# A change to a kernel

A Trainium2 kernel in raw Bass. Each change is traced through the code before it is run; then its result is given, and at the end why.

## The inputs

From the reference program:

~~~python
kernel_name = 'mk_gnn_preln_d4_gnn_r8_9b9afd'
~~~

The reference program's inputs, by name, type and shape:

~~~text
x: float32 [1250, 512]
src: int32 [20000]
dst: int32 [20000]
L0_gnn_W_l: float32 [512, 512]
L0_gnn_b_l: float32 [512]
L0_gnn_W_r: float32 [512, 512]
L0_gnn_gamma: float32 [512]
L0_gnn_beta: float32 [512]
L1_gnn_norm1_g: float32 [512]
L1_gnn_norm1_b: float32 [512]
L1_gnn_norm2_g: float32 [512]
L1_gnn_norm2_b: float32 [512]
L1_gnn_W_conv: float32 [512, 512]
L1_gnn_b_conv: float32 [512]
L1_gnn_Wq: float32 [512, 512]
L1_gnn_Wk: float32 [512, 512]
L1_gnn_Wv: float32 [512, 512]
L1_gnn_Wo: float32 [512, 512]
L1_gnn_proj: float32 [256, 64]
L2_gnn_Ws: float32 [8, 512, 64]
L2_gnn_Wb: float32 [8, 64]
L2_gnn_a_w: float32 [8, 128]
L2_gnn_a_b: float32 [8]
L3_gnn_W: float32 [512, 1536]
~~~

## The kernel

This version passes the check below. Parts that the changes do not touch are left out, as marked.

~~~python
from contextlib import ExitStack
import concourse.bass as bass
from concourse import mybir
ALU = mybir.AluOpType
ACT = mybir.ActivationFunctionType
AX = mybir.AxisListType.X
F32, BF16, F16 = mybir.dt.float32, mybir.dt.bfloat16, mybir.dt.float16
I32, I16 = mybir.dt.int32, mybir.dt.int16
RMAX = bass.bass_isa.ReduceOp.max
N, E, D = 1250, 20000, 512
TILES, ROWS = 10, 125
KD = D // 128
CHUNK = 125
CHUNKS = 4
GROUPS = E // (CHUNKS * CHUNK)
H, DH = 8, 64
VA = DH + 1
NPERF, MPERF = 256, 256
PB = NPERF // 128
# ... lines 20 to 25 left out
HEAD_HALF = 5
LEAD = 16
# ... lines 28 to 34 left out
QUAD = 4
BARRED = 2.0 ** 100
HINT = 2.0 ** -25
FLOOR = -18.0
# ... lines 39 to 44 left out
def block_at(ps, rows, t):
    at = 512 * (t // 4) + ROWS * (t % 4)
# ... lines 47 to 51 left out
def gnn_program(nc, a, out, layers=4):
    ctx = ExitStack()
    with ctx:
# ... lines 55 to 62 left out
        cntT = sb("cntT", [128, TILES, N], I16)
# ... lines 64 to 76 left out
        hint_c = sb("hint_c", [128, 1])
        barred_c = sb("barred_c", [128, 1])
# ... lines 79 to 92 left out
        scl1 = sb("scl1", [128, KD])
        shf1 = sb("shf1", [128, KD])
# ... lines 95 to 114 left out
        fold = sb("fold", [128, DH])
# ... lines 116 to 121 left out
        AW = 31808
        arena = sb("arena", [128, AW])
        def region(off, shape, dt=F32):
            n = 1
            for s in shape:
                n *= s
            words = (n * SIZE[dt] + 3) // 4
            assert off + words <= AW, (off, words)
            v = arena[:, off:off + words]
            if dt != F32:
                v = v.bitcast(dt)
            if len(shape) == 2:
                v = v.rearrange("p (a b) -> p a b", a=shape[0])
            if len(shape) == 3:
                v = v.rearrange("p (a b c) -> p a b c", a=shape[0], b=shape[1])
            if len(shape) == 4:
                v = v.rearrange("p (a b c d) -> p a b c d", a=shape[0], b=shape[1], c=shape[2])
            return v
        h_nm = region(0, [TILES, D])
        hT = region(6250, [KD, N])
        rdeg_b = region(11250, [N])
        pos_b = region(12500, [N])
        h_pair = [region(2560 * i, [TILES, D], F16) for i in range(2)]
        G = 13750
# ... lines 146 to 149 left out
        iota_h = region(G + 3900, [N], F16)
# ... lines 151 to 161 left out
        aggT = region(G, [KD, N])
        yT = region(G + 5000, [KD, N])
# ... lines 164 to 166 left out
        cntT_16 = [region(G + 14750 + 625 * i, [N], F16) for i in range(2)]
        oT = region(G + 16800, [KD, NPERF])
# ... lines 169 to 172 left out
        attnT = region(G + 1024, [KD, NPERF])
        sq = region(G + 4096, [2, KD * NPERF])
        kf = region(G + 4096, [H, PB * MPERF])
        qkT = region(G + 8192, [2, KD * NPERF])
        qfT = region(G + 10300, [H, PB * NPERF])
        v_perf = region(G + 16800, [PB, H, VA])
# ... lines 179 to 197 stand in the diff
        hT3 = region(5120, [KD, N])
        w_k, w_q, w_v = [region(10120 + 2048 * i, [KD, D]) for i in range(3)]
# ... lines 200 to 209 stand in the diff
        psS = [small[:, 0:512], small[:, 512:1024]]
        def shift_ps(h):
            return psW[1][0:3 * TILES, 1024:1024 + ROWS] if h == 0 else small[0:3 * TILES, 384:384 + ROWS]
        turned_a = psW[1][0:ROWS, 0:1024].rearrange("p (b c) -> p b c", b=2)[:, :, 0:4 * ROWS].rearrange("p b (c i) -> p b c i", i=ROWS)
# ... lines 214 to 219 left out
        def acc_view(ps):
            return ps[0:ROWS, 0:1024].rearrange("p (u c) -> p u c", u=2)[:, :, 0:HEAD_HALF * VA].rearrange(
                "p u (t d) -> p u t d", d=VA)
        names = """ident_set w_gat_in sel_set x_in edges_in vec_in w_in wv_in wo_in edges_f32 edges_turned
# ... lines 224 to 226 left out
            x_plus_h h1_made h_split cT_wide cT_used lo_wide lo_made lo_used agg_full agg_read w_turned
# ... lines 228 to 230 left out
            atT_out o_full o_out conv_full conv_out wx_full wx_out wa_made c_full
            c_out rows_full rows_out rows_kept cols_turned cols_out gat_w_in ln_made none_made hi_made lo_made2 bb0_in bb1_in
            tb0_in tb1_in max2_made shift_made shift_turned shift_row shift_kept shift_lo_in shift_hi_in masked2
            relu2_made z2_made exp2_made used2 acc2_full acc2_out turned2 ones_set acc_read proj3_full proj3_1 proj3_out v3_full v3_hi v3_out
            stack0_set stack1_set w_maxed w_spread fit_set log_set score3_full score3_read max3_made exp3_made turned3a turned3b
            hi3a hi3b lo3a lo3b pv3_full o3_out folded3 waits_taken var_ready root_out dve_done stored phase_done pool_done""".split()
        S = {n: sem(n) for n in names}
# ... lines 238 to 248 left out
        def after(eng, signal, count):
            if not isinstance(count, int) or count > 0:
                eng.wait_ge(S[signal], count)
        def split_cols(eng, done, dst, rest, src):
            part = [dst[:, i, :] if len(dst.shape) == 3 else dst[:, :, i, :] for i in range(3)]
            done(eng.tensor_copy(part[0], src))
            done(eng.tensor_tensor(rest, src, part[0], ALU.subtract))
            done(eng.tensor_copy(part[1], rest))
            return eng.tensor_tensor(part[2], rest, part[1], ALU.subtract)
# ... lines 258 to 260 left out
        def _(sp):
# ... lines 262 to 273 left out
            for r in range(2):
                sp.dma_start(proj_nat[:, :, DH * r:DH * r + DH],
# ... lines 276 to 279 left out
            sp.dma_start(w_b, a["L1_gnn_Wk"].rearrange(rows, p=128)).then_inc(S["w_in"], 16)
            sp.dma_start(wv, a["L1_gnn_Wv"].rearrange(rows, p=128)).then_inc(S["wv_in"], 16)
            sp.dma_start(wo, a["L1_gnn_Wo"].rearrange(rows, p=128)).then_inc(S["wo_in"], 16)
            phase_end(sp, 3)
# ... lines 284 to 290 stand in the diff
            phase_end(sp, 4)
            def sources_in(h):
                sp.dma_start(b_bc[h % 2], rows_kept[H + h, :].partition_broadcast(128)).then_inc(S[f"bb{h % 2}_in"], 16)
            def targets_in(h):
                sp.dma_start(t_bc[h % 2], rows_kept[h, :].partition_broadcast(128)).then_inc(S[f"tb{h % 2}_in"], 16)
            def shift_in(h, signal, lo, hi):
                parts3 = shift_kept[h, :].rearrange("(r i) -> r i", r=3)
                sp.dma_start(ln_hi[ROWS:128, lo:hi, :], parts3.unsqueeze(1).to_broadcast([3, hi - lo, N])).then_inc(S[signal], 16)
            sp.wait_ge(S["rows_out"], 1)
            sp.dma_start(rows_kept, tb_rows[0:2 * H, :]).then_inc(S["rows_kept"], 16)
            sp.wait_ge(S["rows_kept"], 16)
            sources_in(0)
            sp.wait_ge(S["wx_out"], TILES)
            targets_in(0)
            sources_in(1)
            targets_in(1)
            for h in range(H):
                sp.wait_ge(S["shift_row"], h + 1)
                sp.dma_start(shift_kept[h, :].rearrange("(q c) -> q c", c=ROWS), w_row[:, :]).then_inc(S["shift_kept"], 16)
                sp.wait_ge(S["shift_kept"], 16 * (h + 1))
                if h >= 1:
                    sp.wait_ge(S["masked2"], TILES * (h - 1) + HEAD_HALF)
                shift_in(h, "shift_lo_in", 0, HEAD_HALF)
                if 1 <= h < H - 1:
                    sp.wait_ge(S["relu2_made"], TILES * h)
                    targets_in(h + 1)
                if h + 2 < H:
                    sp.wait_ge(S["max2_made"], TILES * (h + 1))
                    sources_in(h + 2)
                if h >= 1:
                    sp.wait_ge(S["masked2"], TILES * h)
                shift_in(h, "shift_hi_in", HEAD_HALF, TILES)
# ... lines 323 to 327 left out
            def stack(h):
                g, b, own = h // 2, h % 2, slice(DH * (h % 2), DH * (h % 2) + DH)
                for dst, src in ((q_both[b][0:DH, :], q_hi), (q_both[b][DH:128, :], q_lo), (k_both[b][0:DH, :], k_hi),
                                 (k_both[b][DH:128, :], k_hi), (k_rest[b][0:DH, :], k_lo)):
                    sp.dma_start(dst, src[own, g, :]).then_inc(S[f"stack{b}_set"], 16)
# ... lines 333 to 342 left out
            for n, part in ((18, slice(0, D - DH)), (20, slice(D - DH, D))):
                sp.wait_ge(S["acc_read"], H + n)
                sp.dma_start(rows_out[:, :, part], x_nm[0:ROWS, :, part]).then_inc(S["stored"], 16)
# ... lines 346 to 348 left out
        def _(pool):
# ... lines 350 to 354 left out
            pool.memset(bar_c[:, :], BARRED).then_inc(S["bars_set"], 1)
# ... lines 356 to 381 left out
            for t in range(TILES):
                pool.wait_ge(S["h_made"], t + 1)
                pool.tensor_tensor(x_nm[0:ROWS, t, :], x_nm[0:ROWS, t, :], h32[t % RING][0:ROWS, :], ALU.add).then_inc(S["x_plus_h"], 1)
# ... lines 385 to 390 left out
            pool.memset(v_gat[0:ROWS, :, :, DH], 1.0).then_inc(S["ones_set"], 1)
# ... lines 392 to 407 left out
        def _(act):
            def copy(dst, src, **k):
                return act.activation(dst, src, ACT.Copy, **k)
            for n in range(2 * KD):
                act.wait_ge(S["w_turned"], n + 1)
                w = (w_a, w_b)[n // KD]
                copy(w[:, n % KD, :], psW[n % 2][:, 512 * (n // 2 % 3):512 * (n // 2 % 3) + 512]).then_inc(S["w_turn_read"], 1)
            def turned_counts(t, r):
# ... lines 416 to 419 left out
                copy(cntT[0:ROWS, lo:hi, t * ROWS:(t + 1) * ROWS], src).then_inc(S["counts_turn_read"], 1)
            for t in range(TILES):
# ... lines 422 to 426 left out
                copy(cnt_f[t % 3][0:ROWS, :], psW[t % 2][0:ROWS, 0:N], accum_out=deg_col[0:ROWS, t:t + 1]).then_inc(S["counts_f32"], 1)
                if t == 0:
                    act.wait_ge(S["bars_set"], 1)
                act.activation(mask[0:ROWS, t, :], psW[t % 2][0:ROWS, 0:N], ACT.Relu, bias=bar_c[0:ROWS, :], scale=-BARRED).then_inc(S["mask_made"], 1)
# ... lines 431 to 436 left out
            copy(row_sb[:, :], psS[1][0:3 * TILES, 0:ROWS]).then_inc(S["deg_row_out"], 1)
# ... lines 438 to 442 left out
            def scale_y(func):
                for half in range(2):
                    nodes = slice(half * HEAD_HALF * ROWS, (half + 1) * HEAD_HALF * ROWS)
                    for f in range(KD):
                        act.activation(yT[:, f, nodes], yT[:, f, nodes], func, bias=shf[:, f:f + 1],
                                       scale=scl[:, f:f + 1]).then_inc(S["y_scaled"], 1)
# ... lines 449 to 451 left out
            def relu_norm(l):
                take_root(ROWS, TILES)
                act.wait_ge(S["ln_ready"], l + 1)
                for t in range(TILES):
# ... lines 456 to 461 left out
                    act.activation(dst, x_nm[0:ROWS, t, :], ACT.Relu, bias=nbias[0:ROWS, t:t + 1],
                                   scale=rstd[0:ROWS, t:t + 1]).then_inc(S["h_made"], 1)
# ... lines 464 to 467 left out
            def widen(l, big):
                for half in range(2):
                    for j in range(TILES):
# ... lines 471 to 473 left out
                        elif n >= TILES:
                            act.wait_ge(S["agg_full"], 2 * l + half)
                        copy(cntT_16[j % 2][0:ROWS, :], cntT[0:ROWS, j, :]).then_inc(S["cT_wide"], 1)
                    with act.If(big > 0):
                        for j in range(TILES):
                            n = TILES * (2 * l + half) + j
                            if j >= 2:
                                act.wait_ge(S["lo_used"], n - 1)
# ... lines 482 to 487 stand in the diff
            widen(0, big)
            act.wait_ge(S["vec_in"], 16 * 10)
            act.wait_ge(S["x_plus_h"], TILES)
            for f in range(KD):
                act.wait_ge(S["y_full"], f + 1)
                act.activation(yT[:, f, :], psW[f % 2][:, 0:N], ACT.Identity, bias=bl_c[:, f:f + 1]).then_inc(S["y_out"], 1)
# ... lines 494 to 497 left out
            if layers >= 2:
                relu_norm(1)
                take_root(128, KD)
                for r in range(2):
                    act.wait_ge(S["qk_full"], r + 1)
                    act.mul(qkT[:, r, :], psW[r][:, 0:KD * NPERF], DH ** -0.25).then_inc(S["qk_out"], 1)
                act.wait_ge(S["proj_turned"], 1)
                copy(projT[:, :], psW[1][:, 1024:1024 + MPERF]).then_inc(S["proj_out"], 1)
                act.wait_ge(S["kbias_set"], 1)
                for h in range(H):
                    for b in range(PB):
                        e = act.activation(kf[:, h, MPERF * b:MPERF * b + MPERF], head_bank(h)[:, MPERF * b:MPERF * b + MPERF],
                                           ACT.Exp, bias=kbias[:, h, b:b + 1])
                    e.then_inc(S["kf_exp"], 1)
                for h in range(H):
                    act.wait_ge(S["uq_max"], h + 1)
                    for b in range(PB):
                        e = act.activation(qf[:, h, MPERF * b:MPERF * b + MPERF], head_bank(h)[:, MPERF * b:MPERF * b + MPERF],
                                           ACT.Exp, bias=qbias[:, h, b:b + 1])
                    e.then_inc(S["qf_exp"], 1)
                for h in range(H):
                    act.wait_ge(S["qf_turned"], h + 1)
                    copy(qfT[:, h, :], psS[h % 2][:, :]).then_inc(S["qfT_out"], 1)
                act.wait_ge(S["at_turned"], 1)
                copy(attnT.rearrange("p k n -> p (k n)"), psW[0][:, 0:KD * NPERF]).then_inc(S["atT_out"], 1)
                act.wait_ge(S["o_full"], 1)
# ... lines 524 to 547 stand in the diff
                    copy(w_row[:, :], shift_ps(h)).then_inc(S["shift_row"], 1)
                def positive_part(n):
                    h, t = divmod(n, TILES)
                    act.wait_ge(S[f"tb{h % 2}_in"], 16 * (h // 2 + 1))
                    after(act, "used2", n - RINGS + 1)
                    act.activation(ring[n % RINGS][0:ROWS, :], t_bc[h % 2][0:ROWS, :], ACT.Relu, scale=0.8,
                                   bias=b08[0:ROWS, h, t:t + 1]).then_inc(S["relu2_made"], 1)
                def acc_out(h):
                    after(act, "turned2", h)
# ... lines 557 to 571 stand in the diff
                positive_part(0)
                positive_part(1)
                for n in range(H * TILES):
                    h, t = divmod(n, TILES)
# ... lines 576 to 579 left out
                    act.activation(row, row, ACT.Exp, bias=b02[0:ROWS, h, t:t + 1]).then_inc(S["exp2_made"], 1)
# ... lines 581 to 586 left out
            if layers >= 4:
                relu_norm(3)
                for t in range(TILES):
# ... lines 590 to 592 left out
                    act.activation(v_pair[0:ROWS, t, :, 0, :], psS[t % 2][0:ROWS, :].rearrange("p (h d) -> p h d", h=H), ACT.Copy,
                                   scale=fit[0:ROWS, 0:1]).then_inc(S["v3_hi"], 1)
                for n in range(2 * KD):
                    act.wait_ge(S["proj3_full"], n + 1)
                    act.activation((k_hi, q_hi)[n // KD][:, n % KD, :], psW[n % 2][:, 0:N], ACT.Copy,
                                   scale=fit[:, 1 + n // KD:2 + n // KD]).then_inc(S["proj3_1"], 1)
                def upper(n):
                    pair, s = n // 2, n % 2
                    dst = turned[pair % 2][0:ROWS, :, s, :]
                    act.wait_ge(S["turned3a"], n + 1)
                    if s == 0:
                        after(act, "pv3_full", pair - 1)
                    act.mul(dst[:, 0:8, :].rearrange("p (b c) i -> p b c i", b=2), turned_a, UP).then_inc(S["hi3a"], 1)
                    act.wait_ge(S["turned3b"], n + 1)
                    act.mul(dst[:, 8:10, :], turned_b, UP).then_inc(S["hi3b"], 1)
                for n in range(H * TILES + 5):
                    if n >= 6 and n % 2 == 0:
# ... lines 610 to 616 stand in the diff
                        act.wait_ge(S["max3_made"], n + 1)
                        row = row3[n % ROWS3][0:ROWS, :]
                        act.activation(row, row, ACT.Exp, bias=neg_max[0:ROWS, n % TILES:n % TILES + 1], scale=unit[0:ROWS, 0:1],
                                       accum_out=den3[0:ROWS, n:n + 1]).then_inc(S["exp3_made"], 1)
            phase_end(act, 6)
        @block.vector
        def _(dve):
            done = Order(dve, S["dve_done"])
            tt, ts, stt = dve.tensor_tensor, dve.tensor_scalar, dve.scalar_tensor_tensor
# ... lines 626 to 647 left out
            done(ts(tile_hi, tile_lo, float(ROWS), None, ALU.add))
            done(tt(flag[0], largest, tile_lo.unsqueeze(2).to_broadcast(shape), ALU.is_ge))
            done(tt(flag[1], smallest, tile_hi.unsqueeze(2).to_broadcast(shape), ALU.is_lt))
            done(tt(flag[0], flag[0], flag[1], ALU.mult))
            done(tt(flag[1], flag[0], up, ALU.mult))
# ... lines 653 to 688 left out
            def rsqrt(dst, var):
                rows, cols = dst.shape
                ts(var_eps[0:rows, 0:cols], var, EPS, None, ALU.add).then_inc(S["var_ready"], 1)
# ... lines 692 to 694 left out
            def ln_stats(l):
# ... lines 696 to 702 left out
                stt(nbias[0:ROWS, :], mv[0:ROWS, :, 0], -1.0, rstd[0:ROWS, :], ALU.mult, ALU.mult).then_inc(S["ln_ready"], 1)
                for t in range(TILES):
                    dve.wait_ge(S["h_turned"], TILES * l + t + 1)
                    dve.tensor_copy((hT if l < 3 else hT3)[:, :, t * ROWS:(t + 1) * ROWS], psS[t % 2][:, 0:KD * ROWS].rearrange("p (k c) -> p k c", k=KD)).then_inc(S["hT_made"], 1)
                    if l < 2:
                        dve.wait_ge(S["h1_made"], TILES * l + t + 1)
                        stt(h_pair[1][0:ROWS, t, :], h32[t % RING][0:ROWS, :], HS, h_pair[0][0:ROWS, t, :], ALU.mult, ALU.subtract).then_inc(S["h_split"], 1)
            def low_counts(l, half, big):
                with dve.If(big > 0):
                    for j in range(TILES):
                        dve.wait_ge(S["lo_wide"], TILES * (2 * l + half) + j + 1)
                        tt(cntT_16[j % 2][0:ROWS, :], cntT[0:ROWS, j, :], cntT_16[j % 2][0:ROWS, :], ALU.subtract).then_inc(S["lo_made"], 1)
            def bn_over_nodes(src, ready, gamma, beta, s_out, b_out):
# ... lines 716 to 720 left out
                for f in range(KD):
                    s = dve.bn_aggr(bnv[:, f, :], bns[:, f, :, :].rearrange("p c s -> p (c s)"))
                done(s)
                rsqrt(s_out[:, :], bnv[:, :, 1])
# ... lines 725 to 730 stand in the diff
                    tt(x_nm[0:ROWS, t, :], x_nm[0:ROWS, t, :], psS[t % 2][0:ROWS, :], ALU.add).then_inc(S["x_updated"], 1)
                    if t >= 1:
                        dve.wait_ge(S["x_updated"], base + t)
                        x_stats(t - 1)
                dve.wait_ge(S["x_updated"], base + TILES)
            def sums(h, signal, steps):
                dve.wait_ge(S[signal], steps)
                acc = acc_view(small)
                rd = rden[0:ROWS, :]
                rd2 = rd.rearrange("p (u t) -> p u t", u=2)
                done(ts(rd2, acc[:, :, :, DH], TINY, None, ALU.max))
                done(dve.reciprocal(rd, rd))
                done(tt(head_sum[0:ROWS, :, :, :], acc[:, :, :, 0:DH], rd2.unsqueeze(3).to_broadcast([ROWS, 2, HEAD_HALF, DH]), ALU.mult))
                xs = x_nm[0:ROWS, :, :].rearrange("p t (h d) -> p t h d", h=H)[:, :, h, :]
                tt(xs, xs, head_sum[0:ROWS, :, :, :].rearrange("p u t d -> p (u t) d"), ALU.add).then_inc(S["acc_read"], 1)
# ... lines 746 to 748 left out
            done(blocks_out(dve.tensor_copy, pos_b, psW[0], 128))
            done(dve.tensor_reduce(bnd[:, 0, 0:1], pos_b[0:1, :], AX, ALU.max))
            done(ts(bnd[:, 0, 0:1], bnd[:, 0, 0:1], EXACT16, None, ALU.is_gt))
            done(dve.tensor_copy(bounds_i[:, 3 * TILES:3 * TILES + 1], bnd[:, 0, 0:1]))
            phase_end(dve, 1)
            big = has_big_count(dve)
            ln_stats(0)
            done(ts(rdeg_b, pos_b, 1.0, None, ALU.max))
            done(dve.reciprocal(rdeg_b, rdeg_b))
            done(ts(rdeg_b, rdeg_b, 1.0 / HS, None, ALU.mult))
            done(ts(pos_b, pos_b, 1.0, None, ALU.min))
            for k in range(KD):
                if k % 2 == 0:
                    low_counts(0, k // 2, big)
                    dve.wait_ge(S["agg_full"], k // 2 + 1)
                tt(aggT[:, k, :], psW[k % 2][:, 0:N], rdeg_b, ALU.mult).then_inc(S["agg_read"], 1)
            dve.wait_ge(S["vec_in"], 16 * 10)
            bn_over_nodes(yT, lambda f: dve.wait_ge(S["y_out"], f + 1), ga0_c, be0_c, scl, shf).then_inc(S["y_stats"], 1)
# ... lines 767 to 769 left out
            if layers >= 2:
                ln_stats(1)
                bn_over_nodes(hT, lambda f: dve.wait_ge(S["hT_made"], TILES * 2), g1_c, b1_c, scl1, shf1).then_inc(S["bn1_ready"], 1)
                done(dve.memset(v_perf[:, :, :, DH:VA], 1.0))
                dve.wait_ge(S["v_full"], 1)
                for b in range(PB):
                    c = dve.tensor_copy(v_perf[:, b, :, 0:DH], psS[b][:, :].rearrange("p (h d) -> p h d", h=H))
                c.then_inc(S["v_out"], 1)
                dve.wait_ge(S["qk_out"], 2)
                tt(sq, qkT, qkT, ALU.mult).then_inc(S["sq_made"], 1)
# ... lines 780 to 789 left out
                stt(kbias[:, :, :], kdiag[:, :, :], -1.0, kmaxa[:, :].unsqueeze(2).to_broadcast([128, H, PB]),
                    ALU.mult, ALU.subtract).then_inc(S["kbias_set"], 1)
                for h in range(H):
                    dve.wait_ge(S["kf_exp"], h + 1)
                    ts(kf[:, h, :], kf[:, h, :], MPERF ** -0.5, KEPS, ALU.mult, ALU.add).then_inc(S["kf_made"], 1)
                for h in range(H):
                    dve.wait_ge(S["uq_full"], h + 1)
                    done(dve.tensor_reduce(qmax[:, h, :], head_bank(h).rearrange("p (b m) -> p b m", b=PB), AX, ALU.max))
                    stt(qbias[:, h, :], qdiag[:, h, :], -1.0, qmax[:, h, :], ALU.mult, ALU.subtract).then_inc(S["uq_max"], 1)
                for h in range(H):
                    dve.wait_ge(S["qf_exp"], h + 1)
                    ts(qf[:, h, :], qf[:, h, :], MPERF ** -0.5, KEPS, ALU.mult, ALU.add).then_inc(S["qf_made"], 1)
                for h in range(H):
                    dve.wait_ge(S["kv_full"], h + 1)
                    dve.tensor_copy(kv_perf[:, h, :, :], psW[h % 2][:, 0:PB * VA].rearrange("p (b d) -> p b d", b=PB)).then_inc(S["kv_out"], 1)
                for h in range(H):
                    dve.wait_ge(S["at_full"], h + 1)
                    at = psW[h % 2][:, 512:512 + PB * VA].rearrange("p (b d) -> p b d", b=PB)
                    done(ts(pz[:, h, :], at[:, :, DH], KEPS, None, ALU.add))
                    done(dve.reciprocal(pz[:, h, :], pz[:, h, :]))
# ... lines 810 to 824 stand in the diff
                        done(tt(prod, w_gat[:, k, :, :], half, ALU.mult))
# ... lines 826 to 856 stand in the diff
                       ALU.add).then_inc(S["wx_out"], 1)
                def largest_source(q):
                    h, i = divmod(q, TILES)
                    if i == 0:
                        dve.wait_ge(S[f"bb{h % 2}_in"], 16 * (h // 2 + 1))
                        after(dve, "shift_made", h - 1)
                    after(dve, "max2_made", q)
                    take_wait()
# ... lines 865 to 886 stand in the diff
                    dve.wait_ge(S["relu2_made"], n + 1)
                    tt(row, psW[0][0:ROWS, 0:N], row, ALU.add).then_inc(S["z2_made"], 1)
                    if n + LEAD < H * TILES:
                        largest_source(n + LEAD)
                    if n % TILES == 4 and n >= TILES:
                        sums(n // TILES - 1, "turned2", n // TILES)
                    if n >= H * TILES - TILES:
                        t = n - (H - 1) * TILES
                        if t == 0:
                            dve.wait_ge(S["max2_made"], H * TILES)
                        tt(log_tile(t)[0:ROWS, :], ln_hi[0:ROWS, t, :], ln_lo[0:ROWS, t, :], ALU.subtract).then_inc(S["log_set"], 1)
                sums(H - 1, "turned2", H)
                SUM_STEPS = 3
            phase_end(dve, 5)
            if layers >= 4:
                ln_stats(3)
# ... lines 903 to 907 left out
                done(ts(w_all[:, :], w_all[:, :], float(D), LEAST, ALU.mult, ALU.max))
                done(dve.reciprocal(fit[:, :], w_all[:, :]))
                ts(fit[:, :], fit[:, :], TOP16, None, ALU.mult).then_inc(S["fit_set"], 1)
                dve.wait_ge(S["fit_set"], 1)
                done(tt(unit[:, 3:4], fit[:, 1:2], fit[:, 2:3], ALU.mult))
                done(ts(unit[:, 1:2], unit[:, 3:4], DH ** 0.5, None, ALU.mult))
                done(dve.reciprocal(unit[:, 0:1], unit[:, 1:2]))
                done(ts(unit[:, 2:3], unit[:, 0:1], -1.0, None, ALU.mult))
                done(ts(unit[:, 3:4], fit[:, 0:1], UP, None, ALU.mult))
                def scaled_logs(t):
                    dve.wait_ge(S["log_set"], t + 1)
                    return ts(log_tile(t)[0:ROWS, :], log_tile(t)[0:ROWS, :], unit[0:ROWS, 1:2], LOWEST, ALU.mult, ALU.max)
                for t in range(TILES):
                    dve.wait_ge(S["v3_hi"], t + 1)
                    stt(v_pair[0:ROWS, t, :, 1, :], psS[t % 2][0:ROWS, :].rearrange("p (h d) -> p h d", h=H), fit[0:ROWS, 0:1],
                        v_pair[0:ROWS, t, :, 0, :], ALU.mult, ALU.subtract).then_inc(S["v3_out"], 1)
                    scaled_logs(t).then_inc(S["log_set"], 1)
                for n in range(2 * KD):
                    hi, lo = ((k_hi, k_lo), (q_hi, q_lo))[n // KD]
                    dve.wait_ge(S["proj3_1"], n + 1)
                    stt(lo[:, n % KD, :], psW[n % 2][:, 0:N], fit[:, 1 + n // KD:2 + n // KD], hi[:, n % KD, :],
                        ALU.mult, ALU.subtract).then_inc(S["proj3_out"], 1)
                def lower(n):
                    dst = turned[n // 2 % 2][0:ROWS, :, :, :]
# ... lines 932 to 934 left out
                    stt(wide(2 + s), turned_a, UP, wide(s), ALU.mult, ALU.subtract).then_inc(S["lo3a"], 1)
                    dve.wait_ge(S["hi3b"], n + 1)
                    stt(dst[:, 8:10, 2 + s, :], turned_b, UP, dst[:, 8:10, s, :], ALU.mult, ALU.subtract).then_inc(S["lo3b"], 1)
                def add_quad(q):
# ... lines 939 to 942 left out
                    for i in range(QUAD):
                        h, t = divmod(QUAD * q + i, TILES)
                        own = x_nm[0:ROWS, t, DH * h:DH * h + DH]
                        at = 512 + DH * (QUAD * (q % 2) + i)
                        m = stt(own, small[0:ROWS, at:at + DH], den3[0:ROWS, QUAD * q + i:QUAD * q + i + 1], own, ALU.mult, ALU.add)
                    m.then_inc(S["acc_read"], 1)
                dve.wait_ge(S["log_set"], 2 * TILES)
                for n in range(H * TILES + 2):
                    if n < H * TILES:
# ... lines 952 to 955 left out
                        dve.tensor_tensor_reduce(row3[n % ROWS3][0:ROWS, :], psW[0][0:ROWS, 0:N], log_tile(t)[0:ROWS, :], 1.0, LOWEST,
                                                 ALU.add, ALU.max, mcol[0:ROWS, t:t + 1]).then_inc(S["score3_read"], 1)
                        dve.wait_ge(S["score3_read"], n + 1)
                        ts(neg_max[0:ROWS, t:t + 1], mcol[0:ROWS, t:t + 1], unit[0:ROWS, 2:3], CAP, ALU.mult, ALU.min).then_inc(S["max3_made"], 1)
# ... lines 960 to 966 left out
        def _(pe):
# ... lines 968 to 973 left out
            for s in range(2):
                for g in range(CHUNKS):
                    at = (CHUNKS * s + g) * GROUPS
# ... lines 977 to 983 left out
            for n in range(2 * KD):
# ... lines 985 to 987 left out
                for o in range(KD):
                    at = 512 * (n // 2 % 3) + 128 * o
# ... lines 990 to 1051 left out
            def aggregate(l, big):
                def tile(half, j, start):
                    for kk in range(2):
                        k = 2 * half + kk
                        if start and half == 1:
                            pe.wait_ge(S["agg_read"], l * KD + kk + 1)
# ... lines 1058 to 1062 left out
                for half in range(2):
# ... lines 1064 to 1073 left out
                    m.then_inc(S["agg_full"], 1)
            def turn_back(base):
                for t in range(TILES):
                    if t % HEAD_HALF == 0:
                        pe.wait_ge(S["y_scaled"], KD * (2 * (base // TILES) + t // HEAD_HALF + 1))
# ... lines 1079 to 1083 left out
            big = has_big_count(pe)
            turn_h(0)
            aggregate(0, big)
            for f in range(KD):
                pe.wait_ge(*((S["y_out"], f - 1) if f >= 2 else (S["agg_read"], KD - 1 + f)))
                for k in range(2 * KD):
                    w, r = ((w_b, hT), (w_a, aggT))[k // KD]
                    if f == 0 and k == KD:
                        pe.wait_ge(S["agg_read"], KD)
# ... lines 1093 to 1096 left out
            if layers >= 2:
# ... lines 1098 to 1116 left out
                for r in range(2):
                    for hh in range(H // 2):
                        for b in range(PB):
                            at = 2 * ((r * H // 2 + hh) * PB + b)
# ... lines 1121 to 1124 left out
                def features(r, h):
                    p = slice(DH * (h % 2), DH * (h % 2) + DH)
                    for b in range(PB):
                        at = NPERF * (h // 2) + 128 * b
# ... lines 1129 to 1174 left out
                for f in range(KD):
                    for k in range(KD):
                        m = pe.matmul(psW[1][:, NPERF * f:NPERF * f + NPERF], wo[:, k, 128 * f:128 * f + 128], attnT[:, k, :],
# ... lines 1178 to 1180 left out
                aggregate(1, big)
                pe.wait_ge(S["w_in"], 16 * 5)
                for f in range(KD):
                    if f >= 2:
                        pe.wait_ge(S["conv_out"], f - 1)
                    if f == 0:
                        pe.wait_ge(S["agg_read"], 2 * KD - 1)
                    for k in range(KD):
                        if f == 0 and k == KD - 1:
                            pe.wait_ge(S["agg_read"], 2 * KD)
                        m = wide_matmul(pe, psW[f % 2], 128, w_a[:, k, 128 * f:128 * f + 128], aggT[:, k, :], k == 0, k == KD - 1)
# ... lines 1192 to 1196 left out
            if layers >= 3:
# ... lines 1198 to 1201 left out
                for k in range(KD):
                    m = wide_matmul(pe, psW[0], 2 * H, wa[:, k, :], hT[:, k, :], k == 0, k == KD - 1)
                m.then_inc(S["rows_full"], 1)
                for t in range(TILES):
                    if t >= 2:
                        pe.wait_ge(S["wx_out"], t - 1)
                    for k in range(KD):
# ... lines 1209 to 1215 stand in the diff
                        m.then_inc(S["cols_turned"], 1)
                def shift_turn(h):
                    pe.wait_ge(S["shift_made"], h + 1)
                    pe.matmul(shift_ps(h), parts[0:ROWS, :, :].rearrange("p r t -> p (r t)"), ident_bf[0:ROWS, 0:ROWS],
                              start=True, stop=True).then_inc(S["shift_turned"], 1)
                def barred(n):
                    h, t = divmod(n, TILES)
                    if t % HEAD_HALF == 0:
                        pe.wait_ge(S["shift_hi_in" if t else "shift_lo_in"], 16 * (h + 1))
                    if n == 0:
                        pe.wait_ge(S["lo_made2"], TILES)
                    after(pe, "z2_made", n)
                    for lo, hi in PIECES:
                        pe.matmul(psW[0][0:ROWS, lo:hi], sel_w[:, 0:ROWS], ln_hi[:, t, lo:hi], start=True, stop=False)
                    for lo, hi in PIECES:
                        m = pe.matmul(psW[0][0:ROWS, lo:hi], ident_neg[0:ROWS, 0:ROWS], ln_lo[0:ROWS, t, lo:hi], start=False, stop=True)
                    m.then_inc(S["masked2"], 1)
                def weigh2(n):
                    h, t = divmod(n, TILES)
                    pe.wait_ge(S["exp2_made"], n + 1)
                    for c, (lo, hi) in enumerate(PIECES):
                        if t == 0 and h >= 1:
                            pe.wait_ge(S["acc2_out"], 3 * (h - 1) + c + 1)
                        m = pe.matmul(psW[1][0:VA, lo:hi], v_gat[0:ROWS, t, h, :], ring[n % RINGS][0:ROWS, lo:hi],
# ... lines 1240 to 1243 left out
                def turn_out(h):
                    pe.wait_ge(S["acc2_out"], 3 * (h + 1))
                    after(pe, "acc_read", h)
                    for t in range(TILES):
                        m = turn(acc_view(small)[:, t // HEAD_HALF, t % HEAD_HALF, :], o_rows[0:VA, t * ROWS:(t + 1) * ROWS], VA)
                    m.then_inc(S["turned2"], 1)
                pe.wait_ge(S["wx_out"], TILES)
# ... lines 1251 to 1270 left out
            if layers >= 4:
# ... lines 1272 to 1287 left out
                def score(n):
# ... lines 1289 to 1291 left out
                    after(pe, "score3_read", n)
                    own = slice(t * ROWS, (t + 1) * ROWS)
                    b = h % 2
                    wide_matmul(pe, psW[0], ROWS, q_both[b][:, own], k_both[b], True, False)
                    wide_matmul(pe, psW[0], ROWS, q_both[b][0:DH, own], k_rest[b][0:DH, :], False, True).then_inc(S["score3_full"], 1)
                def turn_tile(n):
                    row = row3[n % ROWS3]
                    pe.wait_ge(S["exp3_made"], n + 1)
                    after(pe, "lo3a", n)
# ... lines 1301 to 1303 left out
                    after(pe, "lo3b", n)
# ... lines 1305 to 1307 left out
                def weigh_pair(pair, blocks):
                    h = 2 * pair // TILES
                    if blocks[0] == 0:
# ... lines 1311 to 1318 stand in the diff
                    pe.wait_ge(S["o3_out"], pair + 1)
                    q = pair // 2
# ... lines 1321 to 1329 stand in the diff
                pe.wait_ge(S["acc_read"], H)
                score(0)
                for n in range(H * TILES + 5):
                    if 2 <= n < H * TILES + 2:
# ... lines 1334 to 1361 left out
~~~

## The check

Each version is built for the chip and then run in the instruction-level simulator with its race detector on. The run must end, and the outputs must be finite and agree with the reference within bounds. A version can fail by a data race, a semaphore race, a deadlock, NaN or inf, wrong values, a read of memory that it has not written, or a refusal by the build. The simulator fills memory that was never written with NaN and refuses most reads of bytes that still belong to an earlier tile. The race detector takes semaphore waits and drains, with what follows from them, as order. Queue order serves between TensorE's matmuls and transposes, except in the row-tile case below; on another engine it does not order a compute instruction's write after an earlier compute instruction's read, whatever the distance. It also counts as data races, when nothing orders them, two engines on one PSUM bank and 32-partition quadrant, reads included; two matmuls from different row tiles of one tiling mode into one bank and quadrant; and two Pool instructions in which different Q7 cores both read or both write the same 16 partitions, the cores being counted from each operand's start partition. A wait on an engine's compute instruction covers its earlier compute instructions. Most reads of SBUF or PSUM bytes last written under another tensor's name are refused, padding included.

## Change 1, to the kernel above

~~~diff
--- before.py
+++ after.py
@@ -179,19 +179,19 @@
         kv_perf = region(G + 8192, [H, PB, VA])
         h_gat = region(G + 6250, [TILES, D])
         ln_hi = region(0, [TILES, N], BF16)
-        ln_lo = region(G, [TILES, N], F16)
+        ln_lo = cntT[:, :, :].bitcast(F16)
         ln_row = [region(o, [N]) for o in (11250, 5000)]
         none_row = [region(12500 + 625 * i, [N], BF16) for i in range(2)]
         v_gat = region(G + 6250, [TILES, H, VA])
         w_gat = region(G + 12700, [KD, H, DH])
-        a_rows = region(G + 14750, [H, 2 * DH])
-        wb_row = region(G + 15774, [H, DH])
-        prod = region(G + 16286, [H, DH])
+        a_rows = region(G + 8750, [H, 2 * DH])
+        wb_row = region(G + 16000, [H, DH])
+        prod = region(G + 7500, [H, DH])
         ab_row = region(G + 18050, [H])
         tb_rows = region(G + 16800, [N])
         b_bc = [region(o, [N]) for o in (G + 11450, G + 12700)]
         t_bc = [region(G + 13950 + 1250 * i, [N]) for i in range(2)]
-        junk = region(G + 16450, [N], BF16)
+        junk = region(G + 16512, [N], BF16)
         ring = [region(6250 + 1250 * i, [N]) for i in range(RINGS)]
         o_rows = region(12500, [N])
         mask = cnt[:, :, :].bitcast(BF16)
@@ -200,10 +200,13 @@
         k_hi, k_lo, q_hi, q_lo = [region(o, [KD, N], F16) for o in (0, 2500, 21504, 24004)]
         v_pair = region(16384, [TILES, H, 2, DH], F16)
         q_both, k_both, k_rest = [[region(10120 + 1875 * b + 625 * i, [N], F16) for b in range(2)] for i in range(3)]
-        o_wide = [region(13870 + 500 * i, [2, 2 * ROWS]) for i in range(2)]
+        o_sum = [region(13870 + 250 * i, [2 * ROWS]) for i in range(2)]
         turned = [region(5120 + 2500 * i, [TILES, 4, ROWS], F16) for i in range(2)]
         row3 = [region(26504 + 1250 * i, [N]) for i in range(ROWS3)]
+        log_last = region(AW - N, [N])
         def log_tile(t):
+            if t == TILES - 1:
+                return log_last
             return (cnt, cntT)[t // HEAD_HALF][:, :, :].rearrange("p t n -> p (t n)").bitcast(F32)[:, N * (t % HEAD_HALF):N * (t % HEAD_HALF) + N]
         psW = [ctx.enter_context(nc.psum_tensor(f"wide{i}", [128, 1536], F32)) for i in range(2)]
         small = ctx.enter_context(nc.psum_tensor("small", [128, 1024], F32))
@@ -284,7 +287,6 @@
             sp.dma_start(w_a, a["L1_gnn_W_conv"].rearrange(rows, p=128)).then_inc(S["w_in"], 16)
             for k in range(KD):
                 sp.dma_start(w_gat[:, k, :, :], a["L2_gnn_Ws"][:, 128 * k:128 * k + 128, :].rearrange("h p d -> p h d")).then_inc(S["w_gat_in"], 16)
-            sp.wait_ge(S["agg_full"], 4)
             sp.dma_start(wb_row.rearrange("p h d -> p (h d)"), a["L2_gnn_Wb"].rearrange("h d -> (h d)").partition_broadcast(128)).then_inc(S["gat_w_in"], 16)
             sp.dma_start(a_rows.rearrange("p h d -> p (h d)"), a["L2_gnn_a_w"].rearrange("h d -> (h d)").partition_broadcast(128)).then_inc(S["gat_w_in"], 16)
             sp.dma_start(ab_row, a["L2_gnn_a_b"].partition_broadcast(128)).then_inc(S["gat_w_in"], 16)
@@ -482,6 +484,13 @@
                             else:
                                 act.wait_ge(S["cT_used"], TILES * (2 * l + half) + TILES - 1 + j)
                             copy(cntT_16[j % 2][0:ROWS, :], cntT[0:ROWS, j, :]).then_inc(S["lo_wide"], 1)
+            def log_counts(t):
+                own, pair = ln_row[t % 2 if t < TILES - 1 else 0], none_row[t % 2]
+                after(act, "lo_made2", t - 1 if t < TILES - 1 else t)
+                act.activation(own[0:ROWS, :], cntT[0:ROWS, t, :], ACT.Ln, bias=hint_c[0:ROWS, :]).then_inc(S["ln_made"], 1)
+                after(act, "hi_made", t - 1)
+                act.activation(pair[0:ROWS, :], cntT[0:ROWS, t, :], ACT.Identity, bias=barred_c[0:ROWS, :],
+                               scale=BARRED).then_inc(S["none_made"], 1)
             phase_end(act, 1)
             big = has_big_count(act)
             relu_norm(0)
@@ -524,24 +533,22 @@
                 copy(oT.rearrange("p k n -> p (k n)"), psW[1][:, 0:KD * NPERF]).then_inc(S["o_out"], 1)
                 phase_end(act, 3)
                 widen(1, big)
+                act.wait_ge(S["agg_full"], 4)
+                act.wait_ge(S["agg_read"], 2 * KD)
                 for f in range(KD):
+                    log_counts(2 * f)
+                    log_counts(2 * f + 1)
                     act.wait_ge(S["conv_full"], f + 1)
                     act.activation(yT[:, f, :], psW[f % 2][:, 0:N], ACT.Relu, bias=bc_c[:, f:f + 1]).then_inc(S["conv_out"], 1)
                 take_root(128, KD)
                 act.wait_ge(S["y_stats"], 2)
                 scale_y(ACT.Identity)
+                log_counts(TILES - 2)
             else:
                 phase_end(act, 3)
             phase_end(act, 4)
             if layers >= 3:
                 relu_norm(2)
-                def log_counts(t):
-                    own, pair = ln_row[t % 2 if t < TILES - 1 else 0], none_row[t % 2]
-                    after(act, "lo_made2", t - 1 if t < TILES - 1 else t)
-                    act.activation(own[0:ROWS, :], cntT[0:ROWS, t, :], ACT.Ln, bias=hint_c[0:ROWS, :]).then_inc(S["ln_made"], 1)
-                    after(act, "hi_made", t - 1)
-                    act.activation(pair[0:ROWS, :], cntT[0:ROWS, t, :], ACT.Identity, bias=barred_c[0:ROWS, :],
-                                   scale=BARRED).then_inc(S["none_made"], 1)
                 def shift_out(h):
                     act.wait_ge(S["shift_turned"], h + 1)
                     after(act, "shift_kept", 16 * h)
@@ -557,15 +564,12 @@
                     for c, (lo, hi) in enumerate(PIECES):
                         act.wait_ge(*((S["acc2_full"], 2 * h + c + 1) if c < 2 else (S["used2"], TILES * (h + 1))))
                         copy(o_rows[0:VA, lo:hi], psW[1][0:VA, lo:hi]).then_inc(S["acc2_out"], 1)
-                log_counts(0)
-                log_counts(1)
+                log_counts(TILES - 1)
                 act.wait_ge(S["c_full"], 1)
                 copy(c_col[:, :], psW[1][0:2 * H, 512:513]).then_inc(S["c_out"], 1)
                 act.wait_ge(S["c_out"], 1)
                 act.wait_ge(S["rows_full"], 1)
                 act.activation(tb_rows[0:2 * H, :], psW[0][0:2 * H, 0:N], ACT.Identity, bias=c_col[:, :]).then_inc(S["rows_out"], 1)
-                for t in range(2, TILES):
-                    log_counts(t)
                 shift_out(0)
                 act.wait_ge(S["cols_out"], 1)
                 act.wait_ge(S["lo_made2"], TILES)
@@ -610,7 +614,7 @@
                         pair = (n - 6) // 2
                         act.wait_ge(S["pv3_full"], pair + 1)
                         after(act, "folded3", pair - 1)
-                        copy(o_wide[pair % 2].rearrange("p s c -> p (s c)"), small[:, 0:4 * ROWS]).then_inc(S["o3_out"], 1)
+                        copy(o_sum[pair % 2], small[:, 0:2 * ROWS]).then_inc(S["o3_out"], 1)
                     if 2 <= n < H * TILES + 2:
                         upper(n - 2)
                     if n < H * TILES:
@@ -725,6 +729,14 @@
                 done(tt(s_out[:, :], s_out[:, :], gamma, ALU.mult))
                 done(tt(b_out[:, :], bnv[:, :, 0], s_out[:, :], ALU.mult))
                 return tt(b_out[:, :], beta, b_out[:, :], ALU.subtract)
+            def log_parts(t):
+                own, pair = ln_row[t % 2 if t < TILES - 1 else 0][0:ROWS, :], none_row[t % 2][0:ROWS, :]
+                dve.wait_ge(S["ln_made"], t + 1)
+                dve.wait_ge(S["none_made"], t + 1)
+                after(dve, "lo_made2", t if t >= 8 else 0)
+                tt(ln_hi[0:ROWS, t, :], own, pair, ALU.min).then_inc(S["hi_made"], 1)
+                dve.wait_ge(S["hi_made"], t + 1)
+                stt(ln_lo[0:ROWS, t, :], ln_hi[0:ROWS, t, :], FLOOR, own, ALU.max, ALU.subtract).then_inc(S["lo_made2"], 1)
             def add_back(base):
                 for t in range(TILES):
                     dve.wait_ge(S["z_turned"], base + t + 1)
@@ -810,15 +822,6 @@
                     tt(attn[:, :, h * DH:(h + 1) * DH], at[:, :, 0:DH], pz[:, h, :].unsqueeze(2).to_broadcast([128, PB, DH]),
                        ALU.mult).then_inc(S["at_out"], 1)
                 phase_end(dve, 3)
-                for k in range(KD):
-                    if k % 2 == 0:
-                        low_counts(1, k // 2, big)
-                        dve.wait_ge(S["agg_full"], 2 + k // 2 + 1)
-                    done(stt(aggT[:, k, :], psW[k % 2][:, 0:N], scl1[:, k:k + 1], rdeg_b, ALU.mult, ALU.mult))
-                    stt(aggT[:, k, :], pos_b, shf1[:, k:k + 1], aggT[:, k, :], ALU.mult, ALU.add).then_inc(S["agg_read"], 1)
-                for f in range(KD):
-                    tt(hT[:, f, 0:NPERF], hT[:, f, 0:NPERF], oT[:, f, :], ALU.add)
-                    done(ts(hT[:, f, NPERF:N], hT[:, f, NPERF:N], oT[:, f, NPERF - 1:NPERF], None, ALU.add))
                 def score_weights(r):
                     own, half = slice(H * r, H * r + H), a_rows[:, :, DH * r:DH * r + DH]
                     for k in range(KD):
@@ -826,31 +829,34 @@
                         done(dve.tensor_reduce(wa[:, k, own], prod, AX, ALU.add))
                     done(tt(prod, wb_row, half, ALU.mult))
                     return dve.tensor_reduce(c16[:, own], prod, AX, ALU.add)
-                def add_conv(f):
-                    dve.wait_ge(S["conv_out"], f + 1)
-                    done(tt(yT[:, f, :], yT[:, f, :], hT[:, f, :], ALU.add))
-                    if f == 0:
+                for f in range(KD):
+                    tt(hT[:, f, 0:NPERF], hT[:, f, 0:NPERF], oT[:, f, :], ALU.add)
+                    done(ts(hT[:, f, NPERF:N], hT[:, f, NPERF:N], oT[:, f, NPERF - 1:NPERF], None, ALU.add))
+                for k in range(KD):
+                    if k == KD // 2:
                         dve.wait_ge(S["w_gat_in"], 16 * KD)
                         dve.wait_ge(S["gat_w_in"], 48)
                         done(score_weights(0))
                         done(tt(c16[:, 0:H], c16[:, 0:H], ab_row, ALU.add))
-                    if f == 1:
                         score_weights(1).then_inc(S["wa_made"], 1)
+                    if k % 2 == 0:
+                        low_counts(1, k // 2, big)
+                        dve.wait_ge(S["agg_full"], 2 + k // 2 + 1)
+                    done(stt(aggT[:, k, :], psW[k % 2][:, 0:N], scl1[:, k:k + 1], rdeg_b, ALU.mult, ALU.mult))
+                    stt(aggT[:, k, :], pos_b, shf1[:, k:k + 1], aggT[:, k, :], ALU.mult, ALU.add).then_inc(S["agg_read"], 1)
+                def add_conv(f):
+                    for t in range(max(2 * f - 1, 0), 2 * f + 1):
+                        log_parts(t)
+                    dve.wait_ge(S["conv_out"], f + 1)
+                    done(tt(yT[:, f, :], yT[:, f, :], hT[:, f, :], ALU.add))
                 bn_over_nodes(yT, add_conv, g2_c, b2_c, scl, shf).then_inc(S["y_stats"], 1)
+                log_parts(2 * KD - 1)
                 add_back(TILES)
             else:
                 phase_end(dve, 3)
             phase_end(dve, 4)
             if layers >= 3:
                 ln_stats(2)
-                def log_parts(t):
-                    own, pair = ln_row[t % 2 if t < TILES - 1 else 0][0:ROWS, :], none_row[t % 2][0:ROWS, :]
-                    dve.wait_ge(S["ln_made"], t + 1)
-                    dve.wait_ge(S["none_made"], t + 1)
-                    after(dve, "lo_made2", t if t >= 8 else 0)
-                    tt(ln_hi[0:ROWS, t, :], own, pair, ALU.min).then_inc(S["hi_made"], 1)
-                    dve.wait_ge(S["hi_made"], t + 1)
-                    stt(ln_lo[0:ROWS, t, :], ln_hi[0:ROWS, t, :], FLOOR, own, ALU.max, ALU.subtract).then_inc(S["lo_made2"], 1)
                 def values(t):
                     dve.wait_ge(S["wx_full"], t + 1)
                     tt(v_gat[0:ROWS, t, :, 0:DH], psS[t % 2][0:ROWS, :].rearrange("p (h d) -> p h d", h=H), wb_row[0:ROWS, :, :],
@@ -865,22 +871,19 @@
                     dve.tensor_tensor_reduce(junk[0:ROWS, :], b_bc[h % 2][0:ROWS, :], mask[0:ROWS, i, :], 1.0, 2 * NEG, ALU.subtract, ALU.max,
                                              b_max[0:ROWS, h % 2, i:i + 1]).then_inc(S["max2_made"], 1)
                 dve.wait_ge(S["gat_w_in"], 48)
-                for t in range(HEAD_HALF):
-                    log_parts(t)
-                    values(t)
+                log_parts(TILES - 2)
+                log_parts(TILES - 1)
+                values(0)
                 dve.wait_ge(S["cols_turned"], 1)
                 cols = psW[1][0:ROWS, 0:TILES * 2 * H].rearrange("p (t q) -> p q t", t=TILES)
                 dve.tensor_copy(tcol[0:ROWS, :, :], cols[:, 0:H, :])
                 ts(b08[0:ROWS, :, :], cols[:, H:2 * H, :], 0.8, None, ALU.mult)
                 ts(b02[0:ROWS, :, :], cols[:, H:2 * H, :], 0.2, None, ALU.mult).then_inc(S["cols_out"], 1)
-                for t in range(TILES):
-                    largest_source(t)
-                    if t % 2 == 1:
-                        values(HEAD_HALF + t // 2)
-                for t in range(HEAD_HALF, TILES):
-                    log_parts(t)
-                for q in range(TILES, LEAD):
+                values(1)
+                for q in range(LEAD):
                     largest_source(q)
+                    if q % 2 == 1:
+                        values(2 + q // 2)
                 for n in range(H * TILES):
                     row = ring[n % RINGS][0:ROWS, :]
                     dve.wait_ge(S["masked2"], n + 1)
@@ -1209,7 +1212,7 @@
                         m = pe.matmul(psS[t % 2][0:ROWS, :], hT[:, k, t * ROWS:(t + 1) * ROWS],
                                       w_gat[:, k, :, :].rearrange("p h d -> p (h d)"), start=(k == 0), stop=(k == KD - 1))
                     m.then_inc(S["wx_full"], 1)
-                    if t == 2:
+                    if t == 0:
                         pe.wait_ge(S["rows_out"], 1)
                         for i in range(TILES):
                             m = turn(psW[1][0:ROWS, 2 * H * i:2 * H * i + 2 * H], tb_rows[0:2 * H, i * ROWS:(i + 1) * ROWS], 2 * H)
@@ -1311,8 +1314,10 @@
                         pe.wait_ge(S["lo3b"], 2 * pair + 2)
                         after(pe, "o3_out", pair)
                     for j in blocks:
-                        m = pe.matmul(small[:, 0:4 * ROWS], v_pair[0:ROWS, j, h, :, :].rearrange("p c d -> p (c d)"),
-                                      turned[pair % 2][0:ROWS, j, :, :].rearrange("p c i -> p (c i)"), start=(j == 0), stop=(j == TILES - 1))
+                        for part in range(2):
+                            m = pe.matmul(small[:, 0:2 * ROWS], v_pair[0:ROWS, j, h, :, :].rearrange("p c d -> p (c d)"),
+                                          turned[pair % 2][0:ROWS, j, 2 * part:2 * part + 2, :].rearrange("p c i -> p (c i)"),
+                                          start=(j == 0 and part == 0), stop=(j == TILES - 1 and part == 1))
                     if blocks[-1] == TILES - 1:
                         m.then_inc(S["pv3_full"], 1)
                 def fold_pair(pair):
@@ -1321,9 +1326,7 @@
                     after(pe, "acc_read", H + q - 1 if q >= 2 else 0)
                     for s in range(2):
                         at = 512 + DH * (QUAD * (q % 2) + 2 * (pair % 2) + s)
-                        for part in range(2):
-                            m = pe.matmul(small[0:ROWS, at:at + DH], o_wide[pair % 2][:, part, s * ROWS:(s + 1) * ROWS], fold[:, :],
-                                          start=(part == 0), stop=(part == 1))
+                        m = pe.matmul(small[0:ROWS, at:at + DH], o_sum[pair % 2][:, s * ROWS:(s + 1) * ROWS], fold[:, :], start=True, stop=True)
                     m.then_inc(S["folded3"], 1)
                 pe.wait_ge(S["proj3_out"], 2 * KD)
                 pe.wait_ge(S["v3_out"], TILES)
~~~

### Trace

1. Hunks in order.
 - Regions: `ln_lo` becomes a view of `cntT`. `a_rows`, `wb_row`, `prod` and `junk` move. `o_wide` becomes `o_sum`. `log_last` is new for t = 9.
 - SP: `sp.wait_ge(S["agg_full"], 4)` goes.
 - ACT: `log_counts` is defined earlier. Tiles 0 to 7 run in the conv loop, 8 after `scale_y`, 9 after `relu_norm(2)`. New waits are `agg_full` 4 and `agg_read` 8.
 - ACT, layer 4: the copy takes 250 columns into `o_sum`.
 - DVE: `log_parts` is defined earlier and runs in `add_conv`. The hT additions move ahead of the aggregation reads; `score_weights` moves to k = 2.
 - DVE, layer 3: `log_parts` 8 and 9, `values` and `largest_source` are reordered.
 - PE: the column turn moves from t = 2 to t = 0; `weigh_pair` does two matmuls into `small[:, 0:250]`; `fold_pair` does one.

2. Moved regions, offsets from G: `a_rows` 8750 to 9774, `prod` 7500 to 8012, `wb_row` 16000 to 16512, `junk` 16512 to 17137. `cntT_16` is 14750 to 16000, so no target of the early DMAs lies on it. `ab_row`, 18050 to 18058, ends at AW exactly (13750 + 18058 = 31808). oT is 16800 to 17824. Is the removed SP wait then needed? The old `a_rows` at 14750 lay on `cntT_16`; the new one does not. The wait was for that overlap only, as far as the printed regions show.

3. yT is 5000 to 10000, so `prod` lies in yT[:, 2] and `a_rows` in yT[:, 3]. Does a conv write overtake `score_weights`? ACT waits `act.wait_ge(S["agg_read"], 2 * KD)`, and `agg_read` 7 and 8 come from DVE instructions after both `score_weights` calls. A wait on an engine's compute instruction covers its earlier compute instructions, so yT is written later. Closed.

4. `log_counts` in phase 4. `ln_row[0]` at 11250 is `rdeg_b`; `none_row` at 12500 is `pos_b`; `ln_row[1]` at 5000 to 6250 meets the tail of `h_pair[1]` (2560 to 5120). `rdeg_b` and `pos_b` are last read by the instructions behind `agg_read` 8. `h_pair` is read by the PE up to `agg_full` 4. Both are awaited. DVE writes `ln_hi` (0 to 6250) only after `ln_made`, which follows those waits. Closed.

5. `ln_lo` over `cntT`: `log_parts(t)` writes tile t in place after `ln_made` t+1 and `none_made` t+1, so after both ACT reads of that tile. Element sizes are both 2 bytes and the tensor's name is the same. The earlier `low_counts` reads of `cntT` on DVE feed `lo_made`, and what they produce is consumed before `agg_full` 4. Closed.

6. ACT and DVE interleaving in the conv loop.
 - f = 0: ACT runs `log_counts(0)`, `log_counts(1)` with no positive `lo_made2` wait; DVE `add_conv(0)` runs `log_parts(0)`.
 - f = 1: `log_counts(2)` needs `lo_made2` 1, `log_counts(3)` needs 2; DVE runs `log_parts(1)`, `log_parts(2)` before it waits for `conv_out` 2.
 - f = 3: `log_counts(7)` needs 6; DVE runs 5 and 6. Then `log_parts(7)` comes after `y_stats`, and `log_counts(8)` needs `lo_made2` 7.
 - Layer 3: DVE `log_parts(8)` gives `lo_made2` 9; ACT `log_counts(9)` waits exactly for 9.
 No cycle here. ln_hi[8] and ln_hi[9] lie on `ln_row[1]`, and tile 7 is its last user, guarded by `after(dve, "lo_made2", t if t >= 8 else 0)`.

7. hT before aggregation: DVE adds oT to hT. oT is copied by ACT before `phase_end(act, 3)`. The aggregation loop reads `psW`, `scl1`, `shf1`, `rdeg_b` and `pos_b`, not hT. Closed on the printed lines; the body of `phase_end` is left out.

8. Column turn at t = 0. PE finishes `wx_full` 1, then waits `rows_out`. ACT reaches `rows_out` after `log_counts(9)`, which needs DVE `log_parts(8)`, which precedes `values(0)`. DVE runs `values(0)` (`wx_out` 1), then waits `cols_turned`, which PE can give. No cycle yet.

9. The new DVE loop is `for q in range(LEAD): largest_source(q)` followed by `if q % 2 == 1: values(2 + q // 2)`, with LEAD = 16. By hand, after `values(0)` and `values(1)`:
 - q = 1 gives `values(2)`, q = 3 gives 3, q = 5 gives 4, q = 7 gives 5, q = 9 gives 6. After q = 9, `wx_out` is 7.
 - q = 11, 13, 15 would give `values(7)`, `values(8)`, `values(9)`.
 At q = 10, `divmod(10, 10)` is (1, 0), so `dve.wait_ge(S["bb1_in"], 16)` comes first. Who makes that increment? Only `sources_in(1)` raises `bb1_in` the first time.

10. SP order: `sources_in(0)`, then `sp.wait_ge(S["wx_out"], TILES)`, then `targets_in(0)`, `sources_in(1)`, `targets_in(1)`. The wait is for 10. `wx_out` is raised once per `values` call, and DVE is stopped at 7. SP waits for `values(9)`, which stands behind `largest_source(10)`, `(11)` up to `(15)` on DVE; DVE waits for SP. Can the head loop help? It comes after these lines on SP, and `sources_in(2)` would raise `bb0_in`.

11. Did the earlier order avoid this? It ran `largest_source(0)` to `(9)` with `values(5)` to `(9)` inside, so `wx_out` stood at 10 before `largest_source(10)`. The rewritten loop merges the q ≥ 10 calls with the last three `values`. The SP wait cannot be slack: `b_bc[1]` at G + 12700 lies on `w_gat`, read by the PE's value matmuls, and `t_bc[1]` (G + 15200 to 16450) on `wb_row`. The cycle is real: `bb1_in` < 16 and `wx_out` = 7 for ever.

12. The rest, briefly. `junk` still overlaps `tb_rows` (16800 to 18050), but DVE awaits `cols_turned` and `bb0_in`, which follow both readers. `log_tile(5)` covers ln_lo tiles 0 and 1, already read by `masked2`; `log_tile(8)` covers 6 and 7; t = 9 moves out to `log_last`. ROWS3 is left out, so `row3` against `log_last` (30558 on) is not decided here. `weigh_pair` starts the bank once and the second part finds its bits as part 0 left them at the same columns, so it accumulates, as the Trainium skill's PSUM page describes. Both `turned` halves are contiguous 250-element runs. None of this comes before step 10's stop except what steps 2 to 8 closed.

13. Weighing: the DVE and SP cycle in layer 3 is met on every schedule, since both queues are in program order and each wait depends on the other. No certain race or wrong operand was found earlier. The forecast is that the run stops with DVE at `bb1_in` and SP at `wx_out`.

Verdict before the run: it deadlocks (chance of passing: 3 in 100).

### Result

The version deadlocked.

~~~text
DeadlockException: Deadlock detected!
simulate(): machine quiescent with 26 timeline(s) still parked — deadlock:
  Core 0: DVE waits for SP, SP waits for DVE.
  The program has branches, so an instruction said to be still to come may never run.
  Core 0: DVE is stuck at I-4549 (EventSemaphore, just before kernel.py:871): bb1_in (Sem204) is 0 and must be >= 16. SP I-94 (DMACopy, kernel.py:295) would add 16, but comes 
~~~

## Trying a fix

Steps 9 to 11 found it: DVE I-4549 awaits `bb1_in` 16; the message, cut after SP I-94, fits SP waiting for `wx_out` 10. Every `values` must precede `largest_source(10)`. Separately, `log_tile(8)` overwrites `ln_lo[7]` without awaiting DVE's preceding read; `log_set` can order it.

~~~diff
--- before.py
+++ after.py
@@ -883,6 +883,6 @@
                 for q in range(LEAD):
                     largest_source(q)
-                    if q % 2 == 1:
-                        values(2 + q // 2)
+                    if q < TILES - 2:
+                        values(2 + q)
                 for n in range(H * TILES):
                     row = ring[n % RINGS][0:ROWS, :]
@@ -898,4 +898,5 @@
                         if t == 0:
                             dve.wait_ge(S["max2_made"], H * TILES)
+                        after(dve, "log_set", t)
                         tt(log_tile(t)[0:ROWS, :], ln_hi[0:ROWS, t, :], ln_lo[0:ROWS, t, :], ALU.subtract).then_inc(S["log_set"], 1)
                 sums(H - 1, "turned2", H)
~~~

`values(2)` to `values(9)` now follow q = 0 to 7, so `wx_out` reaches 10 before q = 10 and SP can issue `sources_in(1)`. PE's value matmuls need only earlier `values`. The `log_set` waits count earlier DVE writes, so they cannot block. The main risk is `log_last`: with the left-out `ROWS3` at 3, `row3` ends at 30254, below 30558; at 4 it would overlap. A pass is likely. Chance of passing: 77 in 100.

The patched version passed the check.

The run confirms that `wx_out` reaches 10; nothing ran on a chip. The loop hunk cures the deadlock, giving up the `values` spread up to q = 15. The `log_set` hunk, not tested alone, over-orders: only t = 8 needs it. "Every `values` must precede" holds only while SP keeps its `wx_out` wait. The forecast guessed at the left-out `ROWS3`; the pass does not show its value. The check reported no other fault.

## Why change 1 failed

Each queue stops at its wait, as the code shows. Before the change all ten `values` preceded `largest_source(10)`. SP's wait guarded memory: `b_bc[1]` and `t_bc[0]` lie on `w_gat`, `t_bc[1]` on `wb_row`. The Trainium skill's page on debugging hangs lists unsatisfiable semaphore waits as a cause, so a chip would hang too (not run).

The trace in hindsight. The forecast was right, and steps 9 and 10 decided it.

Step 12 is false where it clears `log_tile(8)` over ln_lo tiles 6 and 7 as "already read by `masked2`". DVE reads them too: the `log_tile(7)` subtraction reads tile 7 one trip earlier. At n = 78 the `masked2` 79 wait leads back only to `z2_made` 78, raised before that subtraction. The check does not order a same-engine write after such a read, so a later data race is likely; no run showed it. In the patched version the `log_set` wait at t = 8 orders that write, separately from the deadlock.

The last sentence of step 12 is also inexact: `junk` is written from `largest_source(0)` on, before the stop, and only step 12 itself closes it.

Step 2 is false where it says that the removed SP wait was for the overlap of the old `a_rows` only. The old `wb_row`, G + 15774 to G + 16286, also lay on `cntT_16`, up to G + 16000. Both have moved off it, so the step's conclusion stands.

Step 7 rested on the left-out body of `phase_end`, and step 12 left `ROWS3` open. The deadlock settled neither; the patched version keeps those lines and passes the check.

To carry over. When a loop that consumes DMA results is merged with one that raises a semaphore, count that semaphore at the first trip needing a later DMA, and compare it with the count the DMA queue demands before issuing it.
